# A change to a kernel

A Trainium2 kernel in raw Bass. Each change is traced through the code before it is run; then its result is given, and at the end why.

## The inputs

From the reference program:

~~~python
kernel_name = 'mk_macaron_d2_jaxref_r8_2c658b'
~~~

The reference program's inputs, by name, type and shape:

~~~text
L0_attn_x: float32 [8, 512, 128]
L0_attn_ln_gamma: float32 [128]
L0_attn_ln_beta: float32 [128]
L0_attn_in_proj_w: float32 [128, 512]
L0_attn_conv_w: float32 [256, 4]
L0_attn_conv_b: float32 [256]
L0_attn_x_proj_w: float32 [256, 40]
L0_attn_dt_proj_w: float32 [8, 256]
L0_attn_dt_proj_b: float32 [256]
L0_attn_A_log: float32 [256, 16]
L0_attn_D: float32 [256]
L0_attn_out_proj_w: float32 [256, 128]
L0_attn_glu_w: float32 [128, 256]
L0_attn_glu_b: float32 [256]
L0_ffn_W_gate: float32 [128, 8]
L0_ffn_W1: float32 [8, 128, 512]
L0_ffn_b1: float32 [8, 512]
L0_ffn_W2: float32 [8, 512, 128]
L0_ffn_b2: float32 [8, 128]
L1_attn_Wqkv: float32 [384, 128]
L1_attn_bqkv: float32 [384]
L1_attn_Wout: float32 [128, 128]
L1_attn_bout: float32 [128]
L1_ffn_w1s: float32 [128, 512]
L1_ffn_w2s: float32 [128, 512]
L1_ffn_w3s: float32 [512, 128]
L1_ffn_W1: float32 [8, 128, 512]
L1_ffn_W2: float32 [8, 128, 512]
L1_ffn_W3: float32 [8, 512, 128]
L1_ffn_Wg: float32 [128, 8]
~~~

## The kernel

This version passes the check below. Parts that the changes do not touch are left out, as marked.

~~~python
import math
from contextlib import ExitStack
import numpy as np
import concourse.bass as bass
from concourse import mybir
F32 = mybir.dt.float32
F32R = mybir.dt.float32r
ALU = mybir.AluOpType
ACT = mybir.ActivationFunctionType
AX = mybir.AxisListType
NSEQ, SEQ, D = 8, 512, 128
P = 128
NT = SEQ // P
# ... lines 14 to 16 left out
HC = HID // P
INNER, NST, RANK, TAPS = 256, 16, 8, 4
NH = INNER // P
HEADS, WIN = 16, 64
HD = D // HEADS
# ... lines 22 to 27 left out
        self.sem, self.base, self.unit = sem, base, unit
        self.place = {name: k + 1 for k, name in enumerate(steps)}
    def at(self, rnd, step=None):
        k = self.place[step] if step is not None else 1
        return self.base + self.unit * (rnd * len(self.place) + k)
# ... lines 33 to 35 left out
    def count(self, name, rounds=1, steps=("",), unit=1):
        if name not in self.sems:
            self.sems[name] = self.ctx.enter_context(self.nc.semaphore(name))
            self.held[name] = 0
        base = self.held[name]
        self.held[name] += unit * rounds * len(steps)
        return Count(self.sems[name], base, steps, unit)
# ... lines 43 to 51 left out
def ln_tiles(sb, tag=""):
    return dict(stats=sb("stats" + tag, [P, NT, 6]), mv=sb("mv" + tag, [P, NT, 2]), sd=sb("sd" + tag, [P, NT]),
                rs=sb("rs" + tag, [P, NT]), nm=sb("nm" + tag, [P, NT]), tick=sb("tick" + tag, [P, 1]))
# ... lines 55 to 63 left out
def root(eng, T, eps):
    return eng.activation(T["sd"][:], T["mv"][:, :, 1], ACT.Sqrt, bias=eps[:, 0:1])
# ... lines 66 to 69 left out
def norm_scales(eng, T, C, mv, mv_at, made, rnd, steps):
    eng.wait_ge(mv, mv_at)
    plus_eps(eng, T).then_inc(made.sem)
    eng.tensor_scalar(T["nm"][:], T["mv"][:, :, 0], -1.0, None, ALU.mult).then_inc(made.sem)
# ... lines 74 to 76 left out
    eng.tensor_tensor(T["nm"][:], T["nm"][:], T["rs"][:], ALU.mult).then_inc(made.sem)
def scaled(eng, T, dst, src):
    for k in range(NT):
        x = eng.activation(dst[:, k, :], src[:, k, :], ACT.Identity, bias=T["nm"][:, k:k + 1], scale=T["rs"][:, k:k + 1])
# ... lines 81 to 90 left out
    eng.matmul(out, ahi, bhi, start=True, stop=False)
    eng.matmul(out, ahi, blo, start=False, stop=False)
    return eng.matmul(out, alo, bhi, start=False, stop=True)
def consts(nc, S, sb):
    C = dict(ident=sb("ident", [P, P]), eps=sb("eps", [P, 1]), minus_half=sb("minus_half", [P, 1]), one=sb("one", [P, 1]), pow2=sb("pow2", [P, E]))
# ... lines 96 to 99 left out
        eng.affine_select(out=C["ident"][:], in_=C["ident"][:], compare_op=ALU.not_equal, fill=1.0,
                          base=0, pattern=[[-1, P]], channel_multiplier=1)
# ... lines 102 to 109 left out
def ffn0_weights(a):
    return dict(up=lambda e: a["L0_ffn_W1"][e], down=lambda e: a["L0_ffn_W2"][e].rearrange("(c p) d -> p c d", p=P),
# ... lines 112 to 118 left out
class Side:
    def __init__(self, eng, pieces, places, back=-1):
        self.eng, self.pieces, self.places, self.back, self.begun = eng, pieces, places, back, {}
    def step(self, v):
        s, j = divmod(v, E * HC)
        s -= self.back
        if 0 <= s < NSEQ:
            if s not in self.begun:
                self.begun[s] = self.pieces(self.eng, s)
            for _ in range(self.places.count(j)):
                next(self.begun[s], None)
def weave(*parts):
    slot, live = min(part[0] for part in parts), list(parts)
    while live:
        for part in list(live):
            steps = part[2](slot) if len(part) > 2 else 1
            if slot >= part[0] and any(next(part[1], "end") == "end" for _ in range(steps)):
                live.remove(part)
        slot += 1
def ffn0_up(nc, S, sb, w):
    W = dict(up_hi=sb("up_hi", [P, E, HID], F32R), up_lo=sb("up_lo", [P, E, HID], F32R), dn=sb("dn", [P, E, HC, D]), wg=sb("wg", [P, E]),
# ... lines 140 to 166 left out
def ffn0(S, C, sb, W, tag, x_at, x_ready, acc_at, acc_ready, hbank, ybank, HB, YB, XB, late=0):
    NJ, NR, LEAD = E * HC, 3, 2
    END = NSEQ * NJ
# ... lines 170 to 180 left out
    pa = S.count(n + "_prep_act", NSEQ, ("out", "xT", "hi", "exp"))
    pq = S.count(n + "_prep_pool", NSEQ, ("eps", "neg", "rs", "nm"))
    pp = S.count(n + "_prep_pe", NSEQ, ("T", "gate"))
    up_done, relu, y_done = S.count(n + "_up_done", END), S.count(n + "_relu_done", END), S.count(n + "_down_done", END)
    acc_done = S.count(n + "_acc_done", NSEQ * E)
    bias_p, bias_a, bias_d = S.count(n + "_bias_pe", NSEQ, ("T", "mm")), S.count(n + "_bias_act", NSEQ), S.count(n + "_bias_dve", NSEQ)
    PREP_PE, PREP_ACT, PREP_POOL = (25, 27), (24, 25, 25, 28), (23,)
    PREP_DVE = (22, 22, 25, 27, 27, 27, 27, 29, 29, 29, 29)
    SLOTS = range(-12, END + 7)
    def prep_pool(eng, s):
        norm_scales(eng, T, C, pd.sem, pd.at(s, "mv"), pq, s, ("eps", "neg", "rs", "nm"))
# ... lines 192 to 208 left out
    def prep_act(eng, s):
# ... lines 210 to 212 left out
        eng.wait_ge(pq.sem, pq.at(s, "nm"))
        scaled(eng, T, xn, x_at(s)).then_inc(pa.sem)
# ... lines 215 to 220 left out
        if s >= 2:
            eng.wait_ge(up_done.sem, up_done.at((s - 1) * NJ - 1))
# ... lines 223 to 227 left out
    def prep_dve(eng, s):
        q = s % 2
        eng.wait_ge(*x_ready(s))
        bn_stats(eng, T, x_at(s)).then_inc(pd.sem)
# ... lines 232 to 266 left out
    def pe(eng):
        side = Side(eng, prep_pe, PREP_PE)
        for v in SLOTS:
            if 0 <= v < END:
                s, j = divmod(v, NJ)
# ... lines 272 to 280 left out
            if LEAD <= v < END + LEAD:
                J = v - LEAD
                s, j = divmod(J, NJ)
# ... lines 284 to 296 left out
            s, j = divmod(v, NJ)
# ... lines 298 to 310 left out
            side.step(v)
            yield
    def act(eng):
        side = Side(eng, prep_act, PREP_ACT)
        for v in SLOTS:
            s, j = divmod(v, NJ)
            if 0 <= v < END:
# ... lines 318 to 323 left out
                eng.activation(hf[v % NR][:], HB[hbank(v)].psum[:], ACT.Relu, bias=W["b1"][:, e, c:c + 1]).then_inc(relu.sem)
# ... lines 325 to 327 left out
                    eng.wait_ge(bias_p.sem, bias_p.at(s, "T"))
                    eng.copy(mkT[:], XB.psum[0:E, :]).then_inc(bias_a.sem)
            side.step(v)
            yield
    def dve(eng):
        side = Side(eng, prep_dve, PREP_DVE)
        for v in SLOTS:
            J = v - LEAD - late
            s, j = divmod(J, NJ)
            if 0 <= J < END:
                e, c = divmod(j, HC)
                q = s % 2
                if c == HC - 1:
                    eng.wait_ge(y_done.sem, y_done.at(J))
                    if e == 0:
                        eng.wait_ge(pd.sem, pd.at(s, "mk"))
                        eng.wait_ge(*acc_ready(s))
                    elif e == 1:
                        eng.wait_ge(bias_d.sem, bias_d.at(s))
                    else:
                        eng.wait_ge(acc_done.sem, acc_done.at(s * E + e - 1))
                    Y = YB[ybank(J // HC)].psum
                    for k in range(NT):
                        x = eng.scalar_tensor_tensor(acc_at(s)[:, k, :], Y[:, k * P:(k + 1) * P], mk[q][:, k, e:e + 1], acc_at(s)[:, k, :], ALU.mult, ALU.add)
                    x.then_inc(acc_done.sem)
                if j == HC:
                    eng.wait_ge(bias_p.sem, bias_p.at(s, "mm"))
                    eng.wait_ge(acc_done.sem, acc_done.at(s * E))
                    eng.tensor_tensor(acc_at(s)[:], acc_at(s)[:], XB.psum[:].rearrange("p (k d) -> p k d", d=D), ALU.add).then_inc(bias_d.sem)
            side.step(v)
            yield
    def pool(eng):
        side = Side(eng, prep_pool, PREP_POOL)
        for v in SLOTS:
            side.step(v)
            yield
    def x_read(s):
        return pa.sem, pa.at(s, "out")
    def done(s):
        return acc_done.sem, acc_done.at(s * E + E - 1)
    return dict(pe=pe, act=act, dve=dve, pool=pool, x_read=x_read, done=done, slots=SLOTS, spent=[xT[:], hf[0][:], hf[1][:], hf[2][:]])
def mamba(S, C, sb, a, x_at, x_ready, o_at, o_free, rows_dram, DH, XM):
    NJ, RP, RB, RD = NST * NH, 3, 3, 4
    END, LAG = NSEQ * NJ, 2
    XW = RANK + 2 * NST
    def two(name, shape):
        return [sb(name + str(p) + "_m", shape) for p in range(2)]
    T = ln_tiles(sb, "_m")
    w_in, w_x = sb("w_in", [P, 2 * INNER]), sb("w_x", [P, NH, XW])
    w_dt2, w_out = sb("w_dt2", [RANK, INNER]), sb("w_out", [P, NH, D])
    w_glu, b_glu, ones = sb("w_glu", [P, 2 * D]), sb("b_glu", [1, 2 * D]), sb("ones", [1, P], F32R)
    ones_f, b_hi, b_lo = sb("ones_f", [1, P]), sb("b_hi", [1, 2 * D], F32R), sb("b_lo", [1, 2 * D], F32R)
    rows, cols = sb("rows", [8, P]), sb("cols", [P, 8])
    a_neg, conv_w = sb("a_neg", [P, NH, NST]), sb("conv_w", [P, NH, TAPS])
    xm, skip = sb("xm_m", [P, NT, D]), two("skip", [P, NT, D])
    both, rs, nm, one_rs = sb("both_m", [P, 2, NT]), sb("rs2_m", [P, 2, NT]), sb("nm2_m", [P, 2, NT]), sb("one_rs_m", [P, NT])
    hT = sb("hT", [P, SEQ])
    u, sz = two("u", [P, NH, SEQ]), two("sz", [P, NH, SEQ])
    xdb = sb("xdb", [XW, SEQ])
    dt, du = two("dt", [P, NH, SEQ]), two("du", [P, NH, SEQ])
    ph = [sb(f"ph{r}", [P, SEQ]) for r in range(RP)]
    bt = [sb(f"bt{r}", [P, SEQ]) for r in range(RB)]
    ct = [sb(f"ct{r}", [P, SEQ]) for r in range(RB)]
    db = [sb(f"db{r}", [P, SEQ]) for r in range(RD)]
    y = two("y", [P, NH, SEQ])
    gT, sg = sb("gT", [P, SEQ]), sb("sg", [P, NT, D])
    GAM, BET, CB, DV, DB = 0, 1, 2, 4, 6
    vec_ld, mat_ld = S.dma("m_vectors_loaded", 5), S.dma("m_weights_loaded", 8)
    zeroed = S.count("m_zeroed", 1, ("ones", "one_r", "b_hi", "b_lo"))
    rows_T, a_exp = S.count("m_rows_turned"), S.count("m_a_exp")
# ... lines 398 to 404 stand in the diff
    da_done, db_done = S.count("m_decay_done", END), S.count("m_db_done", END)
    hs_done, ph_done, ys_done = S.count("m_scan_done", END), S.count("m_ph_done", END), S.count("m_ysum_done", NSEQ * (NJ - NH))
# ... lines 407 to 416 stand in the diff
        return ap.rearrange("(h p) -> h p", p=P)
    def sync_weights(eng):
        eng.dma_start(rows[GAM:GAM + 1, :], row(a["L0_attn_ln_gamma"])).then_inc(vec_ld.sem, 16)
        eng.dma_start(rows[BET:BET + 1, :], row(a["L0_attn_ln_beta"])).then_inc(vec_ld.sem, 16)
        eng.dma_start(rows[CB:CB + 2, :], row(a["L0_attn_conv_b"])).then_inc(vec_ld.sem, 16)
        eng.dma_start(rows[DV:DV + 2, :], row(a["L0_attn_D"])).then_inc(vec_ld.sem, 16)
        eng.dma_start(rows[DB:DB + 2, :], row(a["L0_attn_dt_proj_b"])).then_inc(vec_ld.sem, 16)
        eng.dma_start(w_in[:], a["L0_attn_in_proj_w"]).then_inc(mat_ld.sem, 16)
        eng.dma_start(w_x[:], a["L0_attn_x_proj_w"].rearrange("(h p) n -> p h n", p=P)).then_inc(mat_ld.sem, 16)
        eng.dma_start(w_dt2[:], a["L0_attn_dt_proj_w"]).then_inc(mat_ld.sem, 16)
        eng.dma_start(a_neg[:], a["L0_attn_A_log"].rearrange("(h p) n -> p h n", p=P)).then_inc(mat_ld.sem, 16)
        eng.dma_start(conv_w[:], a["L0_attn_conv_w"].rearrange("(h p) n -> p h n", p=P)).then_inc(mat_ld.sem, 16)
        eng.dma_start(w_out[:], a["L0_attn_out_proj_w"].rearrange("(h p) n -> p h n", p=P)).then_inc(mat_ld.sem, 16)
        eng.dma_start(w_glu[:], a["L0_attn_glu_w"]).then_inc(mat_ld.sem, 16)
        eng.dma_start(b_glu[:], a["L0_attn_glu_b"].rearrange("(o n) -> o n", o=1)).then_inc(mat_ld.sem, 16)
    def spread(eng, tile, s, k, ld):
        eng.dma_start(tile[:], rows_dram[s % 2][k:k + 1, :].to_broadcast([P, SEQ])).then_inc(ld.sem, 16)
    def sync(eng):
        for v in SLOTS:
            s, j = divmod(v, NJ)
            if j == 25 and s + 1 < NSEQ:
                eng.wait_ge(pa.sem, pa.at(s + 1, "x"))
                eng.dma_start(rows_dram[(s + 1) % 2], xdb[RANK:XW, :]).then_inc(kept.sem, 16)
            N = (v + 6) // NH
            if v % NH == 0 and 0 <= N < END // NH:
                if N % NST == 0:
                    eng.wait_ge(kept.sem, kept.at(N // NST))
                if N >= RB:
                    eng.wait_ge(db_done.sem, db_done.at(NH * (N - RB) + 1))
                spread(eng, bt[N % RB], N // NST, N % NST, b_ld[N % RB])
            N = (v + 3) // NH
            if v % NH == 1 and 0 <= N < END // NH:
                if N >= RB:
                    eng.wait_ge(ph_done.sem, ph_done.at(NH * (N - RB) + 1))
                spread(eng, ct[N % RB], N // NST, NST + N % NST, c_ld[N % RB])
            yield
    def pool(eng):
        eng.memset(ones_f[:], 1.0).then_inc(zeroed.sem)
        eng.wait_ge(zeroed.sem, zeroed.at(0, "ones"))
        eng.tensor_copy(ones[:], ones_f[:]).then_inc(zeroed.sem)
        eng.wait_ge(mat_ld.sem, mat_ld.at(7))
        eng.tensor_copy(b_hi[:], b_glu[:]).then_inc(zeroed.sem)
        eng.wait_ge(zeroed.sem, zeroed.at(0, "b_hi"))
        eng.tensor_tensor(b_lo[:], b_glu[:], b_hi[:].bitcast(F32), ALU.subtract).then_inc(zeroed.sem)
        side, late = Side(eng, prep_pool, PREP_POOL), Side(eng, tail_pool, TAIL_POOL, 1)
        for v in SLOTS:
            if 0 <= v - LAG < END and (v - LAG) % NJ >= NH:
                ysum(eng, v - LAG)
            if 0 <= v + 3 < END:
                times_b(eng, v + 3)
            late.step(v)
            side.step(v)
            yield
    def prep_pool(eng, s):
        q = s % 2
        eng.wait_ge(pd.sem, pd.at(s, "mv"))
        eng.tensor_scalar(both[:, 0, :], T["mv"][:, :, 1], EPS, None, ALU.add).then_inc(pq.sem)
        eng.tensor_scalar(both[:, 1, :], T["mv"][:, :, 1], 1.0 + EPS, EPS * EPS, ALU.mult, ALU.add).then_inc(pq.sem)
        eng.tensor_scalar(nm[:], T["mv"][:, None, :, 0].to_broadcast([P, 2, NT]), -1.0, None, ALU.mult).then_inc(pq.sem)
        eng.wait_ge(pq.sem, pq.at(s, "eps2"))
        eng.tensor_tensor(rs[:], both[:], C["minus_half"][:, 0:1, None].to_broadcast([P, 2, NT]), ALU.pow).then_inc(pq.sem)
        eng.wait_ge(pq.sem, pq.at(s, "rs"))
        eng.tensor_scalar(one_rs[:], rs[:, 0, :], 1.0, None, ALU.add).then_inc(pq.sem)
        eng.tensor_tensor(nm[:], nm[:], rs[:], ALU.mult).then_inc(pq.sem)
        yield
        for h in range(NH):
            eng.wait_ge(pd.sem, pd.at(s, f"sp{h}"))
            eng.tensor_tensor(du[q][:, h, :], dt[q][:, h, :], u[q][:, h, :], ALU.mult).then_inc(pq.sem)
            yield
    def tail_pool(eng, s):
        q = s % 2
        for h in range(NH):
            eng.wait_ge(td.sem, td.at(s, f"yd{h}"))
            eng.tensor_tensor(y[q][:, h, :], y[q][:, h, :], sz[q][:, h, :], ALU.mult).then_inc(tq.sem)
            yield
        eng.wait_ge(td.sem, td.at(s, "go1"))
        eng.tensor_tensor(o_at(s)[:], o_at(s)[:], skip[q][:], ALU.add).then_inc(tq.sem)
        yield
    def prep_pe(eng, s):
        q = s % 2
        eng.wait_ge(pa.sem, pa.at(s, "out"))
        XM.wait(eng)
        transposes(eng, XM.psum, xm, C["ident"]).then_inc(pp.sem)
        XM.free = (pd.sem, pd.at(s, "h"))
        yield
        for c in (2, 3, 0, 1):
            if c == 2 and s == 0:
                eng.wait_ge(mat_ld.sem, mat_ld.at(7))
            XM.wait(eng)
            eng.matmul(XM.psum[:], w_in[:, c * P:(c + 1) * P], hT[:], start=True, stop=True).then_inc(pp.sem)
            XM.free = (pa.sem, pa.at(s, f"e{c}")) if c >= NH else (pd.sem, pd.at(s, f"c{c}0"))
            yield
        eng.wait_ge(pa.sem, pa.at(s, "u1"))
        XM.wait(eng)
        for h in range(NH):
            x = eng.matmul(XM.psum[0:XW, :], w_x[:, h, :], u[q][:, h, :], start=h == 0, stop=h == NH - 1)
        x.then_inc(pp.sem)
        XM.free = (pa.sem, pa.at(s, "x"))
        yield
        for h in range(NH):
            XM.wait(eng)
            eng.matmul(XM.psum[:], w_dt2[:, h * P:(h + 1) * P], xdb[0:RANK, :], start=True, stop=True).then_inc(pp.sem)
            XM.free = (pa.sem, pa.at(s, f"v{h}"))
            yield
    def prep_act(eng, s):
        q = s % 2
        if s >= 1:
            eng.wait_ge(pp.sem, pp.at(s - 1, "T"))
        eng.wait_ge(pq.sem, pq.at(s, "nm"))
        for k in range(NT):
# ... lines 527 to 544 stand in the diff
            eng.wait_ge(pd.sem, pd.at(s, f"c{h}0"))
            eng.activation(u[q][:, h, :], u[q][:, h, :], ACT.Silu, bias=cols[:, CB + h:CB + h + 1]).then_inc(pa.sem)
            yield
        if s >= 1:
            eng.wait_ge(kept.sem, kept.at(s - 1))
        eng.wait_ge(pp.sem, pp.at(s, "x"))
        eng.copy(xdb[:], XM.psum[0:XW, :]).then_inc(pa.sem)
        yield
        for h in range(NH):
            if s >= 2 and h == 0:
                eng.wait_ge(db_done.sem, db_done.at((s - 1) * NJ - 1))
# ... lines 556 to 564 stand in the diff
        for h in range(NH):
            eng.wait_ge(pa.sem, pa.at(s, f"x{h}"))
            eng.activation(du[q][:, h, :], du[q][:, h, :], ACT.Ln, bias=C["one"][:, 0:1]).then_inc(pa.sem)
            yield
    def prep_dve(eng, s):
        q = s % 2
        eng.wait_ge(*x_ready(s))
        bn_stats(eng, T, x_at(s)).then_inc(pd.sem)
        yield
        eng.wait_ge(pd.sem, pd.at(s, "stats"))
        bn_mean(eng, T).then_inc(pd.sem)
        yield
        if s >= 1:
            eng.wait_ge(pp.sem, pp.at(s - 1, "in1"))
        eng.wait_ge(pp.sem, pp.at(s, "T"))
        eng.tensor_scalar(hT[:], XM.psum[:], cols[:, GAM:GAM + 1], cols[:, BET:BET + 1], ALU.mult, ALU.add).then_inc(pd.sem)
        yield
        for h in range(NH):
            for k in reversed(range(TAPS)):
                back, cv = TAPS - 1 - k, u[q][:, h, :]
                if back == 0:
                    eng.wait_ge(pp.sem, pp.at(s, f"in{h}"))
                    eng.tensor_scalar(cv, XM.psum[:], conv_w[:, h, k:k + 1], None, ALU.mult).then_inc(pd.sem)
                else:
                    eng.wait_ge(pd.sem, pd.at(s, f"c{h}{k + 1}"))
                    eng.scalar_tensor_tensor(cv[:, back:], XM.psum[:, 0:SEQ - back], conv_w[:, h, k:k + 1], cv[:, back:], ALU.mult, ALU.add).then_inc(pd.sem)
                yield
        for h in range(NH):
            eng.wait_ge(pa.sem, pa.at(s, f"l{h}"))
            eng.scalar_tensor_tensor(dt[q][:, h, :], dt[q][:, h, :], 0.0, du[q][:, h, :], ALU.max, ALU.add).then_inc(pd.sem)
            yield
    def tail_pe(eng, s):
        eng.wait_ge(tq.sem, tq.at(s, "y21"))
        XM.wait(eng)
        for h in range(NH):
            x = eng.matmul(XM.psum[:], w_out[:, h, :], y[s % 2][:, h, :], start=h == 0, stop=h == NH - 1)
        x.then_inc(tp.sem)
        XM.free = (ta.sem, ta.at(s, "gT"))
        yield
        for i in range(2):
            XM.wait(eng)
            if s == 0 and i == 0:
                eng.wait_ge(zeroed.sem, zeroed.at(0, "b_lo"))
            for k in range(2):
                dst, t = XM.psum[:, k * 2 * D:(k + 1) * 2 * D], slice((2 * i + k) * P, (2 * i + k + 1) * P)
                eng.matmul(dst, ones[:], b_hi[:], start=True, stop=False)
                eng.matmul(dst, ones[:], b_lo[:], start=False, stop=False)
                x = eng.matmul(dst, gT[:, t], w_glu[:], start=False, stop=True)
            x.then_inc(tp.sem)
            XM.free = (td.sem, td.at(s, f"go{i}"))
            yield
    G = XM.psum[:].rearrange("p (k c) -> p k c", k=2)
    def tail_act(eng, s):
        if s >= 1:
            eng.wait_ge(tp.sem, tp.at(s - 1, "gl1"))
        eng.wait_ge(tp.sem, tp.at(s, "op"))
        eng.activation(gT[:], XM.psum[:], ACT.Gelu).then_inc(ta.sem)
        yield
        for i in range(2):
            if s >= 1 and i == 0:
                eng.wait_ge(td.sem, td.at(s - 1, "go1"))
            eng.wait_ge(tp.sem, tp.at(s, f"gl{i}"))
            eng.activation(sg[:, 2 * i:2 * i + 2, :], G[:, :, D:2 * D], ACT.Sigmoid).then_inc(ta.sem)
            yield
    def tail_dve(eng, s):
        q = s % 2
        for h in range(NH):
            eng.wait_ge(*summed(s * NJ + NJ - NH + h))
            eng.scalar_tensor_tensor(y[q][:, h, :], u[q][:, h, :], cols[:, DV + h:DV + h + 1], y[q][:, h, :], ALU.mult, ALU.add).then_inc(td.sem)
            yield
        for i in range(2):
            if i == 0:
                eng.wait_ge(*o_free(s))
            eng.wait_ge(ta.sem, ta.at(s, f"sg{i}"))
            eng.tensor_tensor(o_at(s)[:, 2 * i:2 * i + 2, :], G[:, :, 0:D], sg[:, 2 * i:2 * i + 2, :], ALU.mult).then_inc(td.sem)
            yield
    def decay(eng, J):
        s, j = divmod(J, NJ)
        if j == 0:
            eng.wait_ge(pd.sem, pd.at(s, "sp1"))
        if J >= 2:
            eng.wait_ge(ph_done.sem, ph_done.at(J - 2))
        eng.activation(DH[J % 2][:], dt[s % 2][:, j % NH, :], ACT.Exp, scale=a_neg[:, j % NH, j // NH:j // NH + 1]).then_inc(da_done.sem)
    def times_b(eng, J):
        s, j = divmod(J, NJ)
        N = J // NH
        if j == 0:
            eng.wait_ge(pq.sem, pq.at(s, "du1"))
        if J >= RD:
            eng.wait_ge(hs_done.sem, hs_done.at(J - RD))
        eng.wait_ge(b_ld[N % RB].sem, b_ld[N % RB].at(N // RB))
        eng.tensor_tensor(db[J % RD][:], du[s % 2][:, j % NH, :], bt[N % RB][:], ALU.mult).then_inc(db_done.sem)
    def scan(eng, J):
        eng.wait_ge(da_done.sem, da_done.at(J))
        eng.wait_ge(db_done.sem, db_done.at(J))
        eng.tensor_tensor_scan(DH[J % 2][:], DH[J % 2][:], db[J % RD][:], 0.0, ALU.mult, ALU.add).then_inc(hs_done.sem)
    def times_c(eng, J):
        s, j = divmod(J, NJ)
        N, n, h = J // NH, j // NH, j % NH
        eng.wait_ge(hs_done.sem, hs_done.at(J))
        eng.wait_ge(c_ld[N % RB].sem, c_ld[N % RB].at(N // RB))
        if n == 0:
            if s >= 2 and h == 0:
                eng.wait_ge(tp.sem, tp.at(s - 2, "op"))
            out = y[s % 2][:, h, :]
        else:
            if J >= RP and (J - RP) % NJ >= NH:
                eng.wait_ge(*summed(J - RP))
            out = ph[J % RP][:]
        eng.tensor_tensor(out, DH[J % 2][:], ct[N % RB][:], ALU.mult).then_inc(ph_done.sem)
    def summed(J):
        s, j = divmod(J, NJ)
        return ys_done.sem, ys_done.at(s * (NJ - NH) + j - NH)
    def ysum(eng, J):
        s, j = divmod(J, NJ)
        eng.wait_ge(ph_done.sem, ph_done.at(J))
        if j >= 2 * NH:
            eng.wait_ge(*summed(J - NH))
        eng.tensor_tensor(y[s % 2][:, j % NH, :], y[s % 2][:, j % NH, :], ph[J % RP][:], ALU.add).then_inc(ys_done.sem)
    def pe(eng):
        side, late = Side(eng, prep_pe, PREP_PE), Side(eng, tail_pe, TAIL_PE, 1)
        for v in SLOTS:
            if v == -NJ:
                eng.wait_ge(vec_ld.sem, vec_ld.at(4))
                eng.transpose(XM.psum[:, 0:8], rows[0:8, :], C["ident"][0:8, 0:8]).then_inc(rows_T.sem)
                XM.free = (ready.sem, ready.at(0, "cols"))
            late.step(v)
# ... lines 692 to 709 stand in the diff
                eng.tensor_copy(cols[:], XM.psum[:, 0:8]).then_inc(ready.sem)
                eng.wait_ge(a_exp.sem, a_exp.at(0))
# ... lines 712 to 719 stand in the diff
    def x_read(s):
# ... lines 721 to 727 stand in the diff
    LN, norms = LB + END - 40, K["norms"][0]
    def pace(slot):
        if slot < LM:
            return 1
        return 1 + (slot % 3 != 0) if slot < LB else int(slot % 5 != 0)
    with ExitStack() as ctx, ExitStack() as scan_ctx:
        def sb(name, shape, dt=F32):
            return ctx.enter_context(nc.sbuf_tensor(name, shape, dt))
        def sb_scan(name, shape, dt=F32):
            return scan_ctx.enter_context(nc.sbuf_tensor(name, shape, dt))
        B = [Bank(b) for b in bank]
        HB, YB, DH, XB, XM = B[0:2], B[2:4], bank[4:6], B[6], B[7]
        rows_dram = [nc.dram_tensor(f"bc_rows{p}", [2 * NST, SEQ], F32, kind="Internal").ap() for p in range(2)]
        x_ld = [S.dma(f"f0_x{p}_loaded", NSEQ // 2) for p in range(2)]
        def x_of(s):
            return K["x"][:, tokens_at(s), :]
        def loaded(s):
            return x_ld[s % 2].sem, x_ld[s % 2].at(s // 2)
        slots_of_first = [slot for slot in range(-12, 2 * END) for _ in range(pace(slot))]
        def slot_of_first(v):
            return slots_of_first[v + 12]
        def first(k, until):
            return k % 2 if slot_of_first(until) <= LB else 0
        def second(k, since):
            return k % 2 if since >= slot_of_first(END + 2) else 1
        M = mamba(S, C, sb_scan, a, x_of, lambda s: A["done"](s), x_of, lambda s: M["x_read"](s), rows_dram, DH, XM)
        scan_end = nc.sbuf_base
        scan_ctx.close()
        K["weights"](lasting)
        sb("scan_rest", [P, (scan_end - nc.sbuf_base) // 4])
        W = ffn0_up(nc, S, sb, f0)
        A = ffn0(S, C, sb, W, "a", x_of, loaded, x_of, loaded, lambda J: first(J, J + 1), lambda G: first(G, 4 * G + 6), HB, YB, XB)
        F = ffn0(S, C, sb, W, "b", x_of, M["done"], x_of, M["done"], lambda J: second(J, LB + J), lambda G: second(G, LB + 4 * G), HB, YB, XB)
        W["raw"] = F["spent"]
        raw_ld, split = [S.dma(f"k_raw{r}_loaded", (E + 1) * NU // 2) for r in range(4)], K["split"]
        def load(eng, s):
            if s >= 2:
                eng.wait_ge(*loaded(s - 2))
            eng.dma_start(x_of(s), tokens(xin, s)).then_inc(x_ld[s % 2].sem, 16)
        def sync(eng):
            load(eng, 0)
            W["sync_small"](eng)
            W["sync_experts"](eng)
            M["sync_weights"](eng)
            for s in range(1, NSEQ):
                load(eng, s)
            weave((LM - NJ, M["sync"](eng)))
            eng.wait_ge(*M["done"](NSEQ - 1))
            eng.dma_start(K["wg"][:], w1["gate"]).then_inc(K["dn_ld"].sem, 16)
            for i, e in enumerate([E] + list(range(E))):
                for u in range(NU):
                    k = NU * i + u
                    if k >= 4:
                        eng.wait_ge(split.sem, split.at(k - 4, "lo"))
                    eng.dma_start(A["spent"][k % 4], w1["up"][u](e)).then_inc(raw_ld[k % 4].sem, 16)
                eng.dma_start(K["dn"][:, e, :, :], w1["down"](e)).then_inc(K["dn_ld"].sem, 16)
            eng.wait_ge(K["dn_ld"].sem, K["dn_ld"].at(E + 1))
        def split_experts(eng):
            W["pool"](eng)
            yield
        def pool(eng):
            weave((-12, A["pool"](eng), pace), (0, split_experts(eng)), (LM - NJ, M["pool"](eng)), (LB - 12, F["pool"](eng)))
            eng.wait_ge(*M["done"](NSEQ - 1))
            for i, e in enumerate([E] + list(range(E))):
                for u in range(NU):
                    k, hi, lo = NU * i + u, K["up_hi"][u][:, e, :], K["up_lo"][u][:, e, :]
                    eng.wait_ge(raw_ld[k % 4].sem, raw_ld[k % 4].at(k // 4))
                    eng.tensor_copy(hi, A["spent"][k % 4]).then_inc(split.sem)
                    eng.wait_ge(split.sem, split.at(k, "hi"))
                    eng.tensor_tensor(lo, A["spent"][k % 4], hi.bitcast(F32), ALU.subtract).then_inc(split.sem)
        def norms_dve(eng):
            for s in range(NSEQ - 1):
                eng.wait_ge(*F["done"](s))
                norms.mean(eng, s)
                yield
                yield
                norms.scale(eng, s)
                yield
                yield
                yield
        def norms_act(eng):
            for s in range(NSEQ - 1):
                yield
                norms.root(eng, s)
# ... lines 812 to 822 stand in the diff
            XB.free = (W["b1_at"].sem, W["b1_at"].at(0))
            weave((-12, A["pe"](eng), pace), (LM - NJ, M["pe"](eng)), (LB - 12, F["pe"](eng)))
        with nc.Block() as block:
            block.sync(sync)
            block.gpsimd(pool)
            block.scalar(act)
            block.vector(dve)
            block.tensor(pe)
def attention(nc, S, C, bank, K, a):
    NB = SEQ // QB
    PADDED = SEQ + 2 * PAD
    BB = 4
    UB = 2 * BB
    GU = HG * NB // UB
    NU = NSEQ * GU
    GD = HG * HD
    RQ = 3
    NG = NSEQ * HG
    scale = float(1.0 / np.sqrt(np.float32(HD)))
    with ExitStack() as ctx:
        def sb(name, shape, dt=F32):
            return ctx.enter_context(nc.sbuf_tensor(name + "_a", shape, dt))
        def two(name, shape):
            return [sb(name + str(p), shape) for p in range(2)]
        qd = [sb(f"qd{r}", [P, NB, HG, QB], F32R) for r in range(RQ)]
        kT = [sb(f"kT{r}", [P, PADDED], F32R) for r in range(RQ)]
        q_strips, k_strips = two("q_strips", [P, SEQ]), two("k_strips", [P, SEQ])
        T = ln_tiles(sb)
        w_q, w_k, w_v, w_o = (sb(n, [P, D]) for n in ("w_q", "w_k", "w_v", "w_o"))
        b_rows, b_cols = sb("b_rows", [2, P]), sb("b_cols", [P, 2])
        b_all, band = sb("b_all", [P, 2, D]), sb("band", [P, KW])
        own, fold = sb("own", [P, GD]), sb("fold", [P, QB])
        xn, xT = sb("xn", [P, NT, D]), sb("xT", [P, SEQ])
        q_hi, q_lo, k_hi, k_lo = (sb(n, [P, SEQ], F32R) for n in ("q_hi", "q_lo", "k_hi", "k_lo"))
        v_tok = xn
        vb = two("vb", [KW, NB + 1, D])
        sc = [sb(f"s{r}", [P, UB, KW]) for r in range(4)]
        mx = [sb(f"mx{r}", [P, UB]) for r in range(4)]
        pT, rc = two("pT", [KW, UB, P]), two("rc", [P, UB])
        o1, oT = two("o1", [P, UB, GD]), sb("oT", [P, SEQ])
        ones, b_vo = o1[0][0:1, 0:P // GD, :].rearrange("p b c -> p (b c)"), o1[1][0:1, :, :].rearrange("p b c -> p (b c)")
        BS, BT, BO, BZ, BX = bank[0:2], bank[2:4], bank[4], bank[5], bank[6:8]
        q_rows = nc.dram_tensor("q_rows", [NSEQ, HEADS, 4, HD, SEQ], F32, kind="Internal").ap()
        k_rows = nc.dram_tensor("k_rows", [NSEQ, HEADS, 4, HD, SEQ], F32, kind="Internal").ap()
        v_rows = nc.dram_tensor("v_rows", [NSEQ * SEQ, D], F32, kind="Internal").ap()
        zeroed = S.count("a_zeroed", 1, ("ones", "qd0", "kT", "vb", "qd1", "qd2"))
        small, mats = S.dma("a_biases_loaded", 1), S.dma("a_weights_loaded", 6)
        tri = S.count("a_masks", 1, ("band", "own", "fold") + tuple(f"{n}{r}" for n in ("ge", "le", "own", "fold") for r in range(HG)))
        bias_p, bias_d = S.count("a_bias_pe", 1, ("cols", "all")), S.count("a_bias_dve", 1, ("cols", "all"))
        ln_d, ln_p = S.count("a_norm_dve", NSEQ, ("stats", "mv", "out")), S.count("a_norm_pool", NSEQ, ("eps", "rs"))
        pp = S.count("a_prep_pe", NSEQ, ("T", "q", "k", "v"))
        pa = S.count("a_prep_act", NSEQ, ("xT", "q", "k"))
        pd = S.count("a_prep_dve", NSEQ, ("q", "k", "v"))
        q_out, k_out, v_out = S.dma("a_q_stored", NSEQ, ("first", "second", "third", "last")), S.dma("a_k_stored", NSEQ, ("first", "second", "third", "last")), S.dma("a_v_stored", NSEQ)
        strip_in = [S.dma(f"a_strips{p}_in", NG // 2, ("k", "q")) for p in range(2)]
        q_set, k_set = S.count("a_queries_set", NG), S.count("a_keys_set", NG)
        v_in = [S.dma(f"a_values{p}_in", NSEQ // 2, ("low", "mid", "high")) for p in range(2)]
        bz_zero = S.count("a_bz_zeroed")
        sc_done, sm_done, max_done, sub_done = S.count("a_scores_done", NU * 2), S.count("a_masked", NU * 2), S.count("a_max_done", NU), S.count("a_less_max", NU)
        exp_done, turned, pT_done = S.count("a_exp_done", NU), S.count("a_p_turned", NU * 2), S.count("a_p_copied", NU * 2)
        pv_done, on_done, own_done = S.count("a_pv_done", NU * 2), S.count("a_out_dve", NU, ("rc", "on")), S.count("a_own_kept", NU)
        ot_done = S.count("a_fold_done", NU)
        oc_done, op_done, r_done, ob_done = S.count("a_oT_copied", NSEQ), S.count("a_proj_done", NSEQ), S.count("a_row_done", NSEQ), S.count("a_bias_added", NSEQ)
        norms = K["norms"][1]
        wT = a["L1_attn_Wqkv"]
        def x_at(s):
            return K["x"][:, tokens_at(s), :]
        def strips(eng, s, g):
            n, heads = s * HG + g, slice(HG * g, HG * g + HG)
            if n >= 2:
                eng.wait_ge(q_set.sem, q_set.at(n - 2))
# ... lines 894 to 928 left out
        def bias_out(eng, s):
            eng.wait_ge(ln_d.sem, ln_d.at(s, "out"))
            eng.wait_ge(bias_d.sem, bias_d.at(0, "all"))
            eng.tensor_tensor(x_at(s), x_at(s), b_all[:, 1:2, :].to_broadcast([P, NT, D]), ALU.add).then_inc(ob_done.sem)
        def less_max(eng, u):
            X, M = sc[u % 4], mx[u % 4]
            eng.wait_ge(max_done.sem, max_done.at(u))
            eng.tensor_tensor(X[:], X[:], M[:, :, None].to_broadcast([P, UB, KW]), ALU.subtract).then_inc(sub_done.sem)
# ... lines 937 to 997 left out
        BANK = dict(T=BX[0], q=BX[1], k=BX[0], v=BX[0], op=BX[1])
        def prep_pe(eng, s, name):
            X = BANK[name]
# ... lines 1001 to 1022 left out
        def prep_act(eng, s, name):
            X = BANK[name]
# ... lines 1025 to 1029 left out
            elif name in ("q", "k"):
# ... lines 1031 to 1036 left out
                eng.activation(hi[:], X[:], ACT.Identity, bias=b_cols[:, col:col + 1]).then_inc(pa.sem)
        def prep_dve(eng, s, name):
            X = BANK[name]
# ... lines 1040 to 1063 left out
        def project_dve(eng, s):
            eng.wait_ge(op_done.sem, op_done.at(s))
            eng.wait_ge(ob_done.sem, ob_done.at(s))
            eng.tensor_tensor(x_at(s), x_at(s), BANK["op"][:].rearrange("p (k d) -> p k d", d=D), ALU.add).then_inc(r_done.sem)
        def norm_stats(eng, s):
            bn_stats(eng, T, x_at(s)).then_inc(ln_d.sem)
            eng.wait_ge(ln_d.sem, ln_d.at(s, "stats"))
            bn_mean(eng, T).then_inc(ln_d.sem)
        def norm_out(eng, s):
# ... lines 1073 to 1075 left out
            normed(eng, T, xn, x_at(s)).then_inc(ln_d.sem)
# ... lines 1077 to 1107 left out
        def mask(eng, u, c):
# ... lines 1109 to 1113 left out
            eng.scalar_tensor_tensor(sc[u % 4][:, c * BB:(c + 1) * BB, :], BS[c][:, 0:BB * KW].rearrange("p (b k) -> p b k", k=KW), scale,
# ... lines 1115 to 1197 left out
        def act(eng):
            for name in ("T", "q", "k"):
                prep_act(eng, 0, name)
# ... lines 1201 to 1203 left out
            for t in range(NU):
# ... lines 1205 to 1207 left out
                for place in range(3):
# ... lines 1209 to 1211 left out
                    for name in PLACES[k][place]:
                        if name == "op" and s >= 1:
                            project_act(eng, s - 1)
                        if name != "op" and s + 1 < NSEQ:
                            prep_act(eng, s + 1, name)
# ... lines 1217 to 1219 left out
        def dve(eng):
# ... lines 1221 to 1228 left out
            for name in ("q", "k", "v"):
                prep_dve(eng, 0, name)
# ... lines 1231 to 1239 left out
            for t in range(NU + 1):
# ... lines 1241 to 1247 left out
                for place in range(3):
                    if t >= 1 and place == 2:
                        normalize(eng, t - 1)
                    for name in PLACES[k][place]:
                        if name == "op" and 1 <= s < NSEQ:
                            project_dve(eng, s - 1)
                        if name != "op" and s + 1 < NSEQ:
                            prep_dve(eng, s + 1, name)
# ... lines 1256 to 1262 left out
                if k == GU - 1 and s >= 1:
                    norms.scale(eng, s - 1)
# ... lines 1265 to 1273 left out
TOK = NSEQ * SEQ
NU = 2
I32, U32 = mybir.dt.int32, mybir.dt.uint32
def ffn1_weights(a):
    def pick(shared, routed):
        return lambda e: a[routed][e] if e < E else a[shared]
    return dict(up=[pick("L1_ffn_w1s", "L1_ffn_W1"), pick("L1_ffn_w2s", "L1_ffn_W2")],
                down=lambda e: pick("L1_ffn_w3s", "L1_ffn_W3")(e).rearrange("(c p) d -> p c d", p=P), gate=a["L1_ffn_Wg"])
class Norms:
    def __init__(self, S, C, K, at_once):
        self.x, self.C, self.T, self.at_once = K["x"], C, K["norm"], at_once
        self.d = S.count("k_norm_dve", NSEQ, ("stats", "mv", "nm") if at_once else ("stats", "mv", "rs", "nm"))
        self.root_done = S.count("k_norm_pool", NSEQ, ("eps", "root")) if at_once else S.count("k_norm_act", NSEQ, ("root",))
    def mean(self, eng, s):
        T, d = self.T, self.d
        if s >= 1:
            eng.wait_ge(d.sem, d.at(s - 1, "nm"))
# ... lines 1291 to 1293 left out
    def root(self, eng, s):
        eng.wait_ge(self.d.sem, self.d.at(s, "mv"))
        if self.at_once:
            plus_eps(eng, self.T).then_inc(self.root_done.sem)
            eng.wait_ge(self.root_done.sem, self.root_done.at(s, "eps"))
            root_inverse(eng, self.T, self.T["scale"][:, tokens_at(s)], self.C).then_inc(self.root_done.sem)
        else:
            root(eng, self.T, self.C["eps"]).then_inc(self.root_done.sem)
    def scale(self, eng, s):
        T, d, t = self.T, self.d, tokens_at(s)
        eng.wait_ge(self.root_done.sem, self.root_done.at(s, "root"))
        if not self.at_once:
            eng.reciprocal(T["scale"][:, t], T["sd"][:]).then_inc(d.sem)
            eng.wait_ge(d.sem, d.at(s, "rs"))
        eng.scalar_tensor_tensor(T["shift"][:, t], T["mv"][:, :, 0], -1.0, T["scale"][:, t], ALU.mult, ALU.mult).then_inc(d.sem)
def ffn1_kept(nc, S, C, sb):
    K = dict(x=sb("x_all", [P, TILES, D]),
# ... lines 1311 to 1314 left out
    K["norm"] = dict(ln_tiles(sb, "_k"), scale=sb("k_scale", [P, TILES]), shift=sb("k_shift", [P, TILES]))
# ... lines 1316 to 1323 left out
        eng.iota(out, [[step, out.shape[1]]], base=base, channel_multiplier=across, allow_small_or_imprecise_dtypes=True).then_inc(made.sem)
# ... lines 1325 to 1328 left out
        eng.affine_select(out=tri_f[:], in_=tri_f[:], compare_op=ALU.is_gt, fill=0.0, base=0, pattern=[[1, P]], channel_multiplier=-1).then_inc(made.sem)
# ... lines 1330 to 1342 left out
def ffn1(nc, S, C, bank, K, M, tag, xout):
    NE, R, U = 6, 4, 4
    EJ, AJ = NE * HC, NSEQ * HC
    xn_tok, yr, lists = M["xn_tok"], M["yr"], M["lists"]
    with ExitStack() as ctx:
# ... lines 1348 to 1353 left out
        rs, nm = norms.T["scale"], norms.T["shift"]
# ... lines 1355 to 1357 left out
        mx, v1, slot_f = (sb(n, [P, NT]) for n in ("mx", "v1", "slot_f"))
# ... lines 1359 to 1370 left out
        HB, HT, XB, YB = B[0:4], B[4:6], B[6], B[7]
        spare_st = S.dma("f1_lists_cleared")
        pa = S.count("f1_prep_act", NSEQ, ("xn", "xT", "hi"))
        x_T, x_lod = S.count("f1_prep_turned", NSEQ), S.count("f1_prep_lo", NSEQ)
        pp = S.count("f1_prep_pe", NSEQ, ("gate", "rank"))
        pd = S.count("f1_prep_dve", NSEQ, ("lg", "max", "ge", "wt", "v1", "st", "o0", "oh", "ohr", "row", "own", "sum", "run", "slot"))
# ... lines 1377 to 1462 left out
        SLOTS, CHOOSE = range(-2, EJ + 2), EJ - 4
# ... lines 1464 to 1497 left out
        def prep_act(eng, s):
            q = s % 2
            eng.wait_ge(norms.d.sem, norms.d.at(s, "nm"))
# ... lines 1501 to 1503 left out
            for k in range(NT):
                t = s * NT + k
                x = eng.activation(xn[s % 4][:, k, :], x_all[:, t, :], ACT.Identity, bias=nm[:, t:t + 1], scale=rs[:, t:t + 1])
# ... lines 1507 to 1515 left out
        def prep_dve(eng, s):
# ... lines 1517 to 1535 left out
            eng.reduce_sum(v1[:], wt[:], AX.X).then_inc(pd.sem)
            eng.wait_ge(pd.sem, pd.at(s, "v1"))
            eng.tensor_tensor(wt[:], wide(v1), pow2, ALU.is_ge).then_inc(pd.sem)
# ... lines 1539 to 1593 left out
        def shared_sum(eng, J):
            s, c = divmod(J, HC)
            if c == HC - 1:
                X = x_all[:, tokens_at(s), :]
# ... lines 1598 to 1617 left out
        def pe(eng):
            turns, gates = prep_steps(eng, turn_pe, R_TURN), prep_steps(eng, gate_pe, R_GATE)
            expert = {}
            for v in SLOTS:
# ... lines 1622 to 1673 left out
        def act(eng):
            prep = prep_steps(eng, prep_act, R_ACT)
            for v in SLOTS:
# ... lines 1677 to 1743 left out
        def dve(eng):
            prep = prep_steps(eng, prep_dve, R_DVE)
            for v in SLOTS:
                if v == -2:
                    norms.mean(eng, NSEQ - 1)
                if v == 1:
                    norms.scale(eng, NSEQ - 1)
# ... lines 1751 to 1795 left out
def program(nc, a, out):
    with ExitStack() as ctx:
        S = Signals(nc, ctx)
        def sb(name, shape, dt=F32):
            return ctx.enter_context(nc.sbuf_tensor(name, shape, dt))
        C = consts(nc, S, sb)
        bank = [ctx.enter_context(nc.psum_tensor(f"bank{b}", [P, SEQ], F32)) for b in range(8)]
        M = dict(xn_tok=nc.dram_tensor("xn_tok", [TOK + P, D], F32, kind="Internal").ap(),
# ... lines 1804 to 1806 left out
        K = ffn1_kept(nc, S, C, sb)
        front(nc, S, C, bank, sb, a["L0_attn_x"], a, f0, K, f1)
        ffn1(nc, S, C, bank, K, M, "_f1", None)
        attention(nc, S, C, bank, K, a)
        ffn1(nc, S, C, bank, K, M, "_f1b", out)
# ... lines 1812 to 1829 left out
~~~

## The check

Each version is built for the chip and then run in the instruction-level simulator with its race detector on. The run must end, and the outputs must be finite and agree with the reference within bounds. A version can fail by a data race, a semaphore race, a deadlock, NaN or inf, wrong values, a read of memory that it has not written, or a refusal by the build. The simulator fills memory that was never written with NaN and refuses most reads of bytes that still belong to an earlier tile.

## Change 1, to the kernel above

~~~diff
--- before.py
+++ after.py
@@ -398,7 +398,7 @@
     ready = S.count("m_consts_ready", 1, ("cols", "a"))
     pd = S.count("m_prep_dve", NSEQ, ("stats", "mv", "h", "c03", "c02", "c01", "c00", "c13", "c12", "c11", "c10", "sp0", "sp1"))
     pq = S.count("m_prep_pool", NSEQ, ("eps", "eps2", "neg", "rs", "one", "nm", "du0", "du1"))
-    pa = S.count("m_prep_act", NSEQ, ("out", "skip", "e2", "e3", "u0", "u1", "x", "v0", "a0", "x0", "v1", "a1", "x1", "l0", "l1"))
+    pa = S.count("m_prep_act", NSEQ, ("out", "e2", "skip", "e3", "u0", "u1", "x", "v0", "v1", "a0", "a1", "x0", "x1", "l0", "l1"))
     pp = S.count("m_prep_pe", NSEQ, ("T", "in2", "in3", "in0", "in1", "x", "dt0", "dt1"))
     kept = S.dma("m_rows_kept", NSEQ)
     b_ld, c_ld = [S.dma(f"m_b{r}_spread", END) for r in range(RB)], [S.dma(f"m_c{r}_spread", END) for r in range(RB)]
@@ -407,10 +407,10 @@
     td = S.count("m_tail_dve", NSEQ, ("yd0", "yd1", "go0", "go1"))
     tq = S.count("m_tail_pool", NSEQ, ("y20", "y21", "fin"))
     tp, ta = S.count("m_tail_pe", NSEQ, ("op", "gl0", "gl1")), S.count("m_tail_act", NSEQ, ("gT", "sg0", "sg1"))
-    PREP_PE = (13, 15, 16, 17, 20, 24, 26, 27)
-    PREP_ACT = (12, 14, 15, 16, 23, 23, 24, 26, 26, 26, 27, 27, 27, 27, 27)
-    PREP_DVE = (9, 9, 14, 18, 18, 19, 19, 21, 21, 22, 22, 28, 28)
-    PREP_POOL = (10, 28, 28)
+    PREP_PE = (8, 10, 12, 14, 18, 22, 23, 24)
+    PREP_ACT = (7, 10, 11, 12, 18, 21, 22, 23, 24, 25, 25, 26, 26, 27, 27)
+    PREP_DVE = (4, 4, 9, 15, 15, 16, 16, 19, 19, 20, 20, 28, 28)
+    PREP_POOL = (6, 28, 28)
     TAIL_PE, TAIL_ACT, TAIL_DVE, TAIL_POOL = (3, 4, 6), (3, 4, 6), (1, 1, 5, 7), (2, 2, 8)
     SLOTS = range(-NJ, END + 10)
     def row(ap):
@@ -527,18 +527,19 @@
             x = eng.activation(xm[:, k, :], x_at(s)[:, k, :], ACT.Identity, bias=nm[:, 1, k:k + 1], scale=rs[:, 1, k:k + 1])
         x.then_inc(pa.sem)
         yield
-        if s >= 2:
-            eng.wait_ge(tq.sem, tq.at(s - 2, "fin"))
-        for k in range(NT):
-            x = eng.activation(skip[q][:, k, :], x_at(s)[:, k, :], ACT.Identity, bias=nm[:, 0, k:k + 1], scale=one_rs[:, k:k + 1])
-        x.then_inc(pa.sem)
-        yield
         for h in range(NH):
             if h == 0 and s >= 2:
                 eng.wait_ge(tq.sem, tq.at(s - 2, "y21"))
             eng.wait_ge(pp.sem, pp.at(s, f"in{NH + h}"))
             eng.activation(sz[q][:, h, :], XM.psum[:], ACT.Silu).then_inc(pa.sem)
             yield
+            if h == 0:
+                if s >= 2:
+                    eng.wait_ge(tq.sem, tq.at(s - 2, "fin"))
+                for k in range(NT):
+                    x = eng.activation(skip[q][:, k, :], x_at(s)[:, k, :], ACT.Identity, bias=nm[:, 0, k:k + 1], scale=one_rs[:, k:k + 1])
+                x.then_inc(pa.sem)
+                yield
         for h in range(NH):
             if s == 0 and h == 0:
                 eng.wait_ge(ready.sem, ready.at(0, "cols"))
@@ -556,9 +557,11 @@
             eng.wait_ge(pp.sem, pp.at(s, f"dt{h}"))
             eng.activation(dt[q][:, h, :], XM.psum[:], ACT.Identity, bias=cols[:, DB + h:DB + h + 1]).then_inc(pa.sem)
             yield
+        for h in range(NH):
             eng.wait_ge(pa.sem, pa.at(s, f"v{h}"))
             eng.activation(du[q][:, h, :], dt[q][:, h, :], ACT.Abs).then_inc(pa.sem)
             yield
+        for h in range(NH):
             eng.wait_ge(pa.sem, pa.at(s, f"a{h}"))
             eng.activation(du[q][:, h, :], du[q][:, h, :], ACT.Exp, scale=-1.0).then_inc(pa.sem)
             yield
@@ -692,18 +695,20 @@
             side.step(v)
             yield
     def act(eng):
-        side, late = Side(eng, prep_act, PREP_ACT), Side(eng, tail_act, TAIL_ACT, 1)
         for v in SLOTS:
             if v == -NJ:
                 eng.wait_ge(mat_ld.sem, mat_ld.at(7))
                 eng.activation(a_neg[:], a_neg[:], ACT.Exp).then_inc(a_exp.sem)
             if 0 <= v + 1 < END:
                 decay(eng, v + 1)
+            yield
+    def act_sides(eng):
+        side, late = Side(eng, prep_act, PREP_ACT), Side(eng, tail_act, TAIL_ACT, 1)
+        for v in SLOTS:
             late.step(v)
             side.step(v)
             yield
     def dve(eng):
-        side, late = Side(eng, prep_dve, PREP_DVE), Side(eng, tail_dve, TAIL_DVE, 1)
         for v in SLOTS:
             if v == -NJ:
                 eng.wait_ge(rows_T.sem, rows_T.at(0))
@@ -712,8 +717,11 @@
                 eng.tensor_scalar(a_neg[:], a_neg[:], -1.0, None, ALU.mult).then_inc(ready.sem)
             if 0 <= v < END:
                 scan(eng, v)
-            if 0 <= v < END:
                 times_c(eng, v)
+            yield
+    def dve_sides(eng):
+        side, late = Side(eng, prep_dve, PREP_DVE), Side(eng, tail_dve, TAIL_DVE, 1)
+        for v in SLOTS:
             late.step(v)
             side.step(v)
             yield
@@ -721,7 +729,7 @@
         return pa.sem, pa.at(s, "skip")
     def done(s):
         return tq.sem, tq.at(s, "fin")
-    return dict(pe=pe, act=act, dve=dve, sync=sync, pool=pool, sync_weights=sync_weights, x_read=x_read, done=done)
+    return dict(pe=pe, act=act, act_sides=act_sides, dve=dve, dve_sides=dve_sides, sync=sync, pool=pool, sync_weights=sync_weights, x_read=x_read, done=done)
 def front(nc, S, C, bank, lasting, xin, a, f0, K, w1):
     NJ, LM, LB = E * HC, 56, 110
     END = NSEQ * NJ
@@ -812,11 +820,11 @@
                 for _ in range(4):
                     yield
         def act(eng):
-            weave((-12, A["act"](eng), pace), (LM - NJ, M["act"](eng)), (LB - 12, F["act"](eng)), (LN, norms_act(eng)))
+            weave((LM - NJ, M["act"](eng)), (-12, A["act"](eng), pace), (LB - 12, F["act"](eng)), (LM - NJ, M["act_sides"](eng)), (LN, norms_act(eng)))
         def dve(eng):
             eng.wait_ge(W["b1_T"].sem, W["b1_T"].at(0))
             eng.tensor_copy(W["b1"][:].rearrange("p e c -> p (e c)"), XB.psum[:, 0:E * HC]).then_inc(W["b1_at"].sem)
-            weave((-12, A["dve"](eng), pace), (LM - NJ, M["dve"](eng)), (LB - 12, F["dve"](eng)), (LN, norms_dve(eng)))
+            weave((LM - NJ, M["dve"](eng)), (-12, A["dve"](eng), pace), (LM - NJ, M["dve_sides"](eng)), (LB - 12, F["dve"](eng)), (LN, norms_dve(eng)))
         def pe(eng):
             eng.wait_ge(W["small"].sem, W["small"].at(0, "b2"))
             eng.transpose(XB.psum[:, 0:E * HC], W["b1_rows"][:], C["ident"][0:E * HC, 0:E * HC]).then_inc(W["b1_T"].sem)
~~~

### Trace

1. Hunks in order:
- `pa` steps are renamed in order: "skip" moves between "e2" and "e3", and the v/a/x steps are grouped by kind.
- `PREP_PE`, `PREP_ACT`, `PREP_DVE` and `PREP_POOL` get earlier slots. DVE's first two pieces go from 9, 9 to 4, 4.
- `prep_act` moves the skip block (skip, nm, one_rs, x_at) after the first `sz` activation.
- `prep_act` splits the loop over dt and du into three loops.
- `act` and `dve` of `mamba` split into a main part and a sides part.
- The returned dict gains two entries.
- `weave` in `act` and `dve` puts the scan parts first and the sides after A (and after F on ACT, before F on DVE).

2. Does `pa` still count what the code emits? `prep_act` now emits out, e2, skip, e3, u0, u1, x, v0, v1, a0, a1, x0, x1, l0, l1. This is the new tuple in order, 15 steps. `PREP_ACT` has 15 entries, `PREP_PE` 8, `PREP_DVE` 13 and `PREP_POOL` 3, matching the pieces. Closed.

3. Can Pool overwrite `nm` or `one_rs` before skip(s-1) has read them? Pool writes after `pd.at(s, "mv")`. Before that, DVE passed c00(s-1), which waits for in0. PE's in0 waits on `XM.free` = e3(s-1), and e3 now follows skip on ACT, a strict FIFO whose count covers skip. The chain holds. `x_read` still names "skip", which also follows "out", so both reads of x are covered.

4. Do the split loops read stale du? `Abs` waits for `v{h}`, `Exp` for `a{h}` and `Ln` for `x{h}`. For h=0, `v0` precedes `v1` in the new order, so each wait is on an increment already issued by ACT. The wait on `db_done` for reuse sits before the first v and so before every du write. XM is released at `v{h}`, and dt1 waits for v0. Fine.

5. Does putting `decay`, `scan` and `times_c` first in a slot create a self-wait? `decay(0)` runs at v=-1, j=31, and needs `sp1` at j=28 of the preparation. That is three slots earlier. `scan(J)` and `times_c(J)` need `decay(J)`, issued on ACT a slot earlier. `tail_dve` at j=1 waits for Pool's last ysum, issued at v = J + 2, against `Side(..., 1)` at J + 2, on another queue. No same-engine cycle shows here.

6. Now the new DVE slots. `prep_dve` begins with `eng.wait_ge(*x_ready(s))` and then `bn_stats`. In `front`, `x_ready` is `lambda s: A["done"](s)`, that is `acc_done.at(s * E + E - 1)`. `acc_done` is incremented by A's own DVE part, on the same queue. Has DVE issued that increment before it reaches the wait?

7. Numbers for NJ. The factor in `4 * G + 6` and `G = J // HC` give HC = 4. `PREP_DVE` of `ffn0` contains 29, so NJ = E * HC is at least 32. Mamba's NJ is 16 * 2 = 32. `LM - NJ` paired with mamba's `SLOTS = range(-NJ, ...)` fits NJ = 32, E = 8. A check on the old code: M starts at slot 56 - 32 = 24 with v = -32, and the old piece at j=9 ran at v = -23, slot 33. A larger NJ would have put that wait before A's issue in the passing version. So NJ = 32.

8. A's side: it starts at slot -12 with v = -12, and `pace` gives one step below slot 56, so A's v equals the slot. The last accumulate of s=0 is J = 31, issued at v = J + LEAD = 33 (late=0). That is slot 33. The old order put A before M within slot 33, so `bn_stats` waited on an increment already issued, with nothing to spare.

9. New code: `Side.step(v)` at v = -28 gives divmod(-28, 32) = (-1, 4), s = 0 after `back=-1`. `PREP_DVE.count(4)` is 2, so `prep_dve(0)` begins. M's sides start at slot 24 with v = -32, so this is slot 28. DVE then issues the wait `acc_done >= 8`. By slot 28, A's v = 28 has reached J = 26 at most. Its accumulates sit at j = 3, 7, ..., 23, six of them. The count can reach 6. Accumulates 7 and 8 belong to slots 29 and 33, behind the wait.

10. Could another engine raise that semaphore, or could the wait be met by other counts? `acc_done` is incremented only by `x.then_inc(acc_done.sem)` in `ffn0`'s `dve`, and F's carries its own name through the tag. No other printed line increments it. LM stays 56 and the start of `dve_sides` is `LM - NJ`, so nothing shifts the sides back by five slots. The new weave order only moves parts within a slot.

11. The second trip as a check: prep for s=1 runs at v = 4, slot 60. A runs two steps at slots 56, 58 and 59 and one at 57 and 60, so its v values end at 63 in slot 60. The last accumulate of s=1 is J = 63 at v = 65. It is also too early, so the first trip is no isolated quirk of the start.

12. Consequence: DVE stands at its wait. Up to that point it has issued no access the diff makes unordered. PE and ACT run on until their own waits on DVE's progress, then every engine stops. The ordering changes of steps 2 to 5 hold, and operand kinds and sizes are unchanged, so no build refusal is in view. The self-wait on the Vector queue is met on every schedule and in the first sequence. The forecast is a deadlock.

Verdict before the run: it deadlocks (chance of passing: 4 in 100).

### Result

The version deadlocked.

~~~text
DeadlockException: Deadlock detected!
simulate(): machine quiescent with 26 timeline(s) still parked — deadlock:
  core 0 I-138: parked on SemWait { wait: SyncWait { sync_type: semaphore, id: 117, ant_name: Some("m_prep_act"), wait_mode: sem_ge_imm, wait_value: Some(7), wait_reg: None }, receive_overhead_ns: 0 }
  core 0 I-2688: parked on SemWait { wait: SyncWait { sync_type: semaphore, id: 116, ant_name: Some("m_prep_pool"), wait_mode: sem_ge_imm, wait_value: Some(6), wait_reg: None }, receive_overhead_ns: 8 }
  core 0 I-5361: parked on SemWait { wait: SyncWait { sync_type: semaphore, id: 154, ant_name: Some("f0a_acc_done"), wait_mode: sem_ge_imm, wait_value: Some(8), wait_reg: None }, receive_overhead_ns: 7 }
[cut]
~~~

## Trying a fix

Step 9 found it: DVE's wait on `f0a_acc_done` for 8 precedes its own increment. ACT lacks `m_prep_pool` 6 (`nm`), sync `m_prep_act` 7 (`x`); the rest is cut. Mamba must start five slots later; restoring only `9, 9` would break the advanced chain.

~~~diff
--- before.py
+++ after.py
@@ -732,9 +732,9 @@
     return dict(pe=pe, act=act, act_sides=act_sides, dve=dve, dve_sides=dve_sides, sync=sync, pool=pool, sync_weights=sync_weights, x_read=x_read, done=done)
 def front(nc, S, C, bank, lasting, xin, a, f0, K, w1):
-    NJ, LM, LB = E * HC, 56, 110
+    NJ, LM, LB = E * HC, 61, 110
     END = NSEQ * NJ
     LN, norms = LB + END - 40, K["norms"][0]
     def pace(slot):
-        if slot < LM:
+        if slot < LM - 5:
             return 1
         return 1 + (slot % 3 != 0) if slot < LB else int(slot % 5 != 0)
~~~

The wait now falls in slot 33 behind A's increment; for s=1 in slot 65, after A's J=63. `LM - 5` keeps A's pace and its banks relative to F. The risk is the handover to F: `go1` of s=0 moves to slot 100, where F's wait for `fin` stands, but `dve_sides` precedes F. Pool issues `fin` in slot 101 without needing later DVE work. Left-out uses of `LM` remain a small risk. Chance of passing: 84 in 100.

The patched version passed the check.

The run confirms that the start five slots later is enough for the wait; the patched version was not run on a chip. The patch cures the fault and keeps the wait. "Mamba must start five slots later" is too strong: moving the early entries of all four `PREP_` tuples to later slots would also put the wait behind the increment. The patch starts all of mamba's work five slots later, scans included, and `fin` of s=0 moves on Pool from slot 96 to slot 101, one slot past F's wait on DVE. No use of `LM` is left out: it is a local name of `front`, and every line of `front` is printed. The pass tests `LM - 5` and the change's other hunks only together.

## Why change 1 failed

A wait on an in-order queue cannot be met by an increment that stands later in the same queue. The order comes from the code, with the Trainium skill's PSUM page calling the VectorE queue strict FIFO. Before the change the piece at j = 9 ran in the very slot of the last accumulate, and `weave` listed A before mamba, so the increment was issued first. The change put that piece in slot 28, five slots before the last accumulate, so a chip would hang too (not run).

The trace in hindsight. Steps 8 and 9 decided it, with the cause later named by the message. Step 11 also holds. Step 3 names the wrong piece: the wait for `in0` stands at `c03`, and `c00` only follows it, so the chain is still there. Step 7 had to infer NJ = 32 because the lines that set E and HID are left out; the parked value of 8 confirms E = 8. The run of the failing version stops before the moved skip block and the split loops get any test. The patched version keeps both changes and passes, which supports steps 3 to 5 in the simulator only.

To carry over. When side pieces are moved to earlier slots in woven in-order queues, compute for each moved wait the slot where its last increment is issued. If the same engine issues that increment, it must come earlier in the emitted order, counting the order of parts within one slot. If another engine issues it, nothing on the way to that increment may need work that stands behind the moved wait.
